# Starting counts and wait targets of the mixing-weight setup semaphore and the finished-pair semaphore

A Trainium2 kernel in raw Bass, reviewed for correctness before it was run.

## The reference

~~~python
import numpy as np
import jax
import jax.numpy as jnp
def _softmax(x, axis=-1):
    return jax.nn.softmax(x, axis=axis)
def _gelu(x):
    return jax.nn.gelu(x, approximate=True)
def _silu(x):
    return jax.nn.silu(x)
def _sigmoid(x):
    return jax.nn.sigmoid(x)
def _layernorm(x, axis=-1, eps=1e-5):
    m = jnp.mean(x, axis=axis, keepdims=True)
    v = jnp.var(x, axis=axis, keepdims=True)
    return (x - m) / jnp.sqrt(v + eps)
def _scatter_add(tgt, idx, src, axis=0):
    return tgt.at[idx].add(src)
def _segment_sum(src, seg, n):
    return jax.ops.segment_sum(src, seg, n)
kernel_name = 'mk_conv_preact_d2_conv_nchw16_0fffe8'
def setup_inputs(seed: int = 0):
    np.random.seed(seed)
    _w = jnp.asarray
    def _rec_inputs():
        import jax
        import jax.numpy as jnp
        _gk = jax.random.key(seed)
        x = -0.000125 + 0.9999 * jax.random.normal(jax.random.fold_in(_gk, 1), (32, 16, 256, 256), jnp.float32)
        return x
    x = _rec_inputs()
    def _L0_conv_setup():
        import jax, jax.numpy as jnp
        from jax import lax
        import numpy as np
        ACTBIT = 8
        B, CIN, COUT, H, W, K = (32, 16, 16, 256, 256, 3)
        key = jax.random.key(seed)
        k1, k2, k3, k4 = jax.random.split(key, 4)
        x = jax.random.normal(k1, (B, CIN, H, W), dtype=jnp.float32)
        weight_int8 = jnp.round(jnp.clip(jax.random.normal(k2, (COUT, CIN, K, K)) * 40.0, -127.0, 127.0)).astype(jnp.float32)
        delta = jax.random.randint(k3, (COUT,), -8, -4).astype(jnp.float32)
        scale_weight = jnp.exp2(delta).astype(jnp.float32)
        bias = jax.random.normal(k4, (COUT,), dtype=jnp.float32)
        return {'x': x, 'weight_int8': weight_int8, 'scale_weight': scale_weight, 'bias': bias}
    _L0_conv_all = _L0_conv_setup()
    _L0_conv_in = {k: v for k, v in _L0_conv_all.items() if k in ('weight_int8', 'scale_weight', 'bias', )}
    del _L0_conv_all
    def _L1_conv_setup():
        import jax, jax.numpy as jnp
        import numpy as np
        from jax import lax
        K = 3
        P = 1
        _CONV_PAD = K - 1 - P
        def _rconv(a, w):
            return lax.conv_general_dilated(a, w, window_strides=(1, 1), padding=[(_CONV_PAD, _CONV_PAD), (_CONV_PAD, _CONV_PAD)], dimension_numbers=('NCHW', 'OIHW', 'NCHW'))
        key = jax.random.key(seed)
        k1, k2, k3, k4, k5 = jax.random.split(key, 5)
        N, C_IN, C_OUT, H, W = (8, 16, 16, 512, 512)
        x = jax.random.normal(k1, (N, C_IN, H, W), dtype=jnp.float32)
        scale = 1.0 / np.sqrt(C_IN * K * K)
        w_real = jax.random.normal(k2, (C_IN, C_OUT, K, K), dtype=jnp.float32) * scale
        w_imag = jax.random.normal(k3, (C_IN, C_OUT, K, K), dtype=jnp.float32) * scale
        b_real = jax.random.normal(k4, (C_OUT,), dtype=jnp.float32) * scale
        b_imag = jax.random.normal(k5, (C_OUT,), dtype=jnp.float32) * scale
        return {'x': x, 'w_real': w_real, 'w_imag': w_imag, 'b_real': b_real, 'b_imag': b_imag}
    _L1_conv_all = _L1_conv_setup()
    _L1_conv_in = {k: v for k, v in _L1_conv_all.items() if k in ('w_real', 'w_imag', 'b_real', 'b_imag', )}
    del _L1_conv_all
    return {
        "x": x,
        "L0_conv_weight_int8": _L0_conv_in["weight_int8"],
        "L0_conv_scale_weight": _L0_conv_in["scale_weight"],
        "L0_conv_bias": _L0_conv_in["bias"],
        "L1_conv_w_real": _L1_conv_in["w_real"],
        "L1_conv_w_imag": _L1_conv_in["w_imag"],
        "L1_conv_b_real": _L1_conv_in["b_real"],
        "L1_conv_b_imag": _L1_conv_in["b_imag"],
    }
def reference(x, L0_conv_weight_int8, L0_conv_scale_weight, L0_conv_bias, L1_conv_w_real, L1_conv_w_imag, L1_conv_b_real, L1_conv_b_imag):
    import jax
    import jax.numpy as jnp
    def _L0_conv_ref(x, weight_int8, scale_weight, bias):
        import jax, jax.numpy as jnp
        from jax import lax
        import numpy as np
        ACTBIT = 8
        B, CIN, COUT, H, W, K = (32, 16, 16, 256, 256, 3)
        n = 2.0 ** (ACTBIT - 1) - 1.0
        x_cl = jnp.transpose(x, (0, 2, 3, 1))
        scale_input = jnp.max(jnp.abs(x_cl)) / 2.0 ** (ACTBIT - 1)
        x_q = jnp.round(jnp.clip(x_cl / scale_input, -n, n))
        w_hwio = jnp.transpose(weight_int8, (2, 3, 1, 0))
        acc = lax.conv_general_dilated(x_q, w_hwio, window_strides=(1, 1), padding=((1, 1), (1, 1)), dimension_numbers=('NHWC', 'HWIO', 'NHWC'))
        out = acc * (scale_input * scale_weight) + bias
        return jnp.transpose(out, (0, 3, 1, 2))
    def _L1_conv_ref(x, w_real, w_imag, b_real, b_imag):
        import jax, jax.numpy as jnp
        import numpy as np
        from jax import lax
        K = 3
        P = 1
        _CONV_PAD = K - 1 - P
        def _rconv(a, w):
            return lax.conv_general_dilated(a, w, window_strides=(1, 1), padding=[(_CONV_PAD, _CONV_PAD), (_CONV_PAD, _CONV_PAD)], dimension_numbers=('NCHW', 'OIHW', 'NCHW'))
        X = jnp.fft.rfftn(x, axes=(-2, -1), norm='backward')
        Xr, Xi = (jnp.real(X), jnp.imag(X))
        wr = jnp.transpose(jnp.flip(w_real, axis=(-2, -1)), (1, 0, 2, 3))
        wi = jnp.transpose(jnp.flip(w_imag, axis=(-2, -1)), (1, 0, 2, 3))
        Yr = _rconv(Xr, wr) - _rconv(Xi, wi) + b_real[:, None, None]
        Yi = _rconv(Xr, wi) + _rconv(Xi, wr) + b_imag[:, None, None]
        Y = lax.complex(Yr, Yi)
        return jnp.fft.irfftn(Y, axes=(-2, -1), norm='backward')
    def _gn(v, G=8, eps=1e-5):
        B_, C_, H_, W_ = v.shape
        g = v.reshape(B_, G, C_ // G, H_, W_)
        m = jnp.mean(g, axis=(2, 3, 4), keepdims=True)
        s = jnp.var(g, axis=(2, 3, 4), keepdims=True)
        return ((g - m) / jnp.sqrt(s + eps)).reshape(v.shape)
    def _ln_c(v, eps=1e-6):
        m = jnp.mean(v, axis=1, keepdims=True)
        s = jnp.var(v, axis=1, keepdims=True)
        return (v - m) / jnp.sqrt(s + eps)
    def _ln_t(v, eps=1e-5):
        m = jnp.mean(v, axis=-1, keepdims=True)
        s = jnp.var(v, axis=-1, keepdims=True)
        return (v - m) / jnp.sqrt(s + eps)
    def _to_tokens(v):
        B_, C_, H_, W_ = v.shape
        return v.reshape(B_, C_, H_ * W_).transpose(0, 2, 1)
    def _from_tokens(t, like):
        B_, C_, H_, W_ = like.shape
        return t.transpose(0, 2, 1).reshape(B_, C_, H_, W_)
    x = x + _L0_conv_ref(_gn(x), L0_conv_weight_int8, L0_conv_scale_weight, L0_conv_bias)
    x = x + _L1_conv_ref(_gn(x), L1_conv_w_real, L1_conv_w_imag, L1_conv_b_real, L1_conv_b_imag)
    return x
_drawn_inputs = setup_inputs
def setup_inputs(seed=0):
    import zlib
    import numpy as np
    out = dict(_drawn_inputs(seed))
    spreads = {}
    factors = {}
    for name, (base, spread) in spreads.items():
        noise = np.random.default_rng([zlib.crc32(name.encode()), seed]).standard_normal(out[name].shape)
        drawn = base * np.exp(spread * noise) if base else spread * noise
        out[name] = jnp.asarray(drawn.astype(out[name].dtype))
    for name, factor in factors.items():
        out[name] = (out[name] * factor).astype(out[name].dtype)
    return out
~~~

## The kernel before

This version passed the check below.

Parts that the change does not touch are left out, as marked.

~~~python
from contextlib import ExitStack
import numpy as np
import concourse.bass as bass
from concourse import mybir
B, C, N = 32, 16, 256
R = 8
HB = N // R
QU = 4
QB = HB // QU
PAIRS = HB // 2
QP = PAIRS // QU
P = R * C
EPS = 1e-5
WSCALE = 64.0
MAGIC = 1.5 * 2.0 ** 23
LEVELS = 128.0
CLIP = 127.0
TAPS = 9
NV = 3
MASKS = 6 + R + 6
MIXES = {(0, 0): (0, 0, 1), (1, 0): (0, 1, 1), (2, 0): (1, 2, 1),
         (0, 1): (1, 0, 1), (1, 1): (1, 1, 1), (2, 1): (0, 2, -1)}
LINE_TERMS = [(1, 0, 0, 0, -1), (2, 1, 0, 1, -1), (2, 0, 1, 0, -1), (1, 1, 1, 1, 1)]
BOUNDARY_LINKS = 16
# ... lines 25 to 81 left out
class Tally:
    def __init__(self, engine, sem):
        self.engine, self.sem, self.base, self.n = engine, sem, 0, 0
    def start(self, base):
        self.base, self.n = base, 0
    def link(self, instruction):
        instruction.then_inc(self.sem, 1)
        self.n += 1
        self.engine.wait_ge(self.sem, self.base + self.n)
def build(nc, x, weight_int8, scale_weight, bias0, w_real, w_imag, b_real, b_imag, out, samples=B):
    fp32, bf16, f16 = mybir.dt.float32, mybir.dt.bfloat16, mybir.dt.float16
    ALU, ACT, AX = mybir.AluOpType, mybir.ActivationFunctionType, mybir.AxisListType
# ... lines 94 to 96 left out
    with ctx:
        def sb(name, shape, dt=fp32):
            return ctx.enter_context(nc.sbuf_tensor(name, shape, dt))
        def pb(name, shape):
            return ctx.enter_context(nc.psum_tensor(name, shape, fp32))
        def sem(name):
            return ctx.enter_context(nc.semaphore(name))
# ... lines 104 to 128 left out
        uv_lo = [sb(f"uv_lo{i}", [P, 8, 2, 64], f16) for i in range(2)]
        bn = sb("bn", [P, PAIRS, 6])
        row_q = sb("row_q", [96, QU, N])
        sums = sb("sums", [P, 2, 2, HB])
        sums_s = sb("sums_s", [P, 3, 2, 3, HB])
        images = sb("images", [P, QU, N])
        iuv_hi = sb("iuv_hi", [P, 2, 2, P], f16)
# ... lines 136 to 138 left out
        small = sb("small", [P, 24])
        line_b = [sb(f"line_b{i}", [P, 2, HB]) for i in range(2)]
        norm = [sb(f"norm{i}", [P, 4]) for i in range(2)]
        part_stat, mean_e = small[:, 0:2], small[:, 2:4]
# ... lines 143 to 149 left out
        su = [floats(t) for t in (z_hi[0], z_lo[0], z_hi[1], z_lo[1])] + \
             [floats(t) for t in (uv_hi[0], uv_hi[1], uv_lo[0], uv_lo[1])]
        mix_wave = su[0][:, 0:HB * 12].rearrange("p (h r j) -> p h r j", h=HB, r=4)
        raw = su[1][:, 0:288].rearrange("p (t o a b) -> p t o a b", t=2, o=C, a=3)
        dl_w = su[1][:, 288:576].rearrange("p (t a s o) -> p t a s o", t=2, a=3, s=3)
# ... lines 155 to 166 left out
                        for i in range(2))
        conv_ps = pb("conv_ps", [P, 2, N])
        misc_ps = pb("misc_ps", [P, 512])
        mix_ps = [[pb(f"mix_ps{i}{half}", [P, 8, 64]) for half in range(2)] for i in range(2)]
        fin_ps = [pb(f"fin_ps{i}", [P, 2, 2, N // 2]) for i in range(2)]
        mean_ps = misc_ps[0:96, 0:N]
        iuv_ps = misc_ps[:, 0:384].rearrange("p (w c) -> p w c", w=4)
        line_ps = (misc_ps[0:64, 384:448], conv_ps[64:128, 1, 0:64])
        isum_ps = misc_ps[:, 448:450]
        stat_ps = misc_ps[:, 452:456]
        rows_ps = conv_ps[:, 0, :].rearrange("p (e w) -> p e w", e=2)
        load_s = [[sem(f"load{i}{q}") for q in range(QU)] for i in range(2)]
        halo_s = [sem(f"halo_s{q}") for q in range(QU)]
        store_s, table_s, weight_s = sem("store_s"), sem("table_s"), sem("weight_s")
        p1_dve, p1_act, first_s = sem("p1_dve"), sem("p1_act"), sem("first_s")
        setup_c, setup_p, pads_s, lin_s, w_done = sem("setup_c"), sem("setup_p"), sem("pads_s"), sem("lin_s"), sem("w_done")
        gstat_s, gpe_s, gpow_s, gmax_s, gall_s, scale_s = (sem(n) for n in (
            "gstat_s", "gpe_s", "gpow_s", "gmax_s", "gall_s", "scale_s"))
        scaled_s, rounded_s, quant_s = sem("scaled_s"), sem("rounded_s"), sem("quant_s")
        conv_s, x1_s, bn_s = sem("conv_s"), sem("x1_s"), sem("bn_s")
        fold_s, foldw_s, sums_done = sem("fold_s"), sem("foldw_s"), sem("sums_done")
        mean_s, meanc_s = sem("mean_s"), sem("meanc_s")
        bound_c, meane_s, gmean_s, e_s, gvar_s, veps_s, pow_s, zb_s = (sem(n) for n in (
            "bound_c", "meane_s", "gmean_s", "e_s", "gvar_s", "veps_s", "pow_s", "zb_s"))
        zbar_s, iuv_s, iuvh_s, iuvl_s, img_mm_s, images_s = (sem(n) for n in (
            "zbar_s", "iuv_s", "iuvh_s", "iuvl_s", "img_mm_s", "images_s"))
        linesc_s, line_mm_s, line_b_s = sem("linesc_s"), sem("line_mm_s"), sem("line_b_s")
        z_s, zw_s, hi_s, lo_2 = sem("z_s"), sem("zw_s"), sem("hi_s"), sem("lo_2")
        mix_1, uvh_s, uvl_1, fin_1, done_1 = (sem(n) for n in ("mix_1", "uvh_s", "uvl_1", "fin_1", "done_1"))
        tick_s = sem("tick_s")
        block = ctx.enter_context(nc.Block())
        conv_of = [[j] if j < 8 else [2 * j - 8, 2 * j - 7] if j < 12 else [] for j in range(PAIRS)]
        def quant_of(j):
            return (1, j + 8) if j < 8 else (2, j - 8)
        def periods(engine, period):
            period(-1, 1, False, True, True)
            with engine.Fori(0, SP2 - 1) as i:
                for u in range(2):
                    period(i, u, True, True, True)
            period(SP2 - 1, 0, True, True, False)
            period(SP2 - 1, 1, True, False, False)
        def pair_of(s, u, j):
            return (u, j, PAIRS * s + j) if j < PAIRS else (1 - u, j - PAIRS, PAIRS * s + j)
        def mixes(mix, conv, j):
            return mix if j < PAIRS else conv
        @block.sync
        def _(sp):
            for name, tile in (("wave_w", wave_w[:]), ("row_mean", row_mean[:]), ("spread", spread[:]),
                               ("turn", turn[:]), ("group", group[:]), ("mask", mask[:]),
                               ("wave_h", wave_h[:]), ("mix_wave", mix_wave)):
                sp.dma_start(tile, table[name]).then_inc(table_s, 16)
            sp.wait_ge(pads_s, 1)
            flat0 = weight_int8.rearrange("o i a b -> i o (a b)")
            for r in range(R):
# ... lines 221 to 240 left out
            with sp.Fori(0, SP2) as i:
                for u in range(2):
                    for q in range(QU):
                        sp.wait_ge(p1_dve, (2 * i + u) * QU + q + 1)
                        sp.sem_inc(tick_s, 1)
                        sp.wait_ge(p1_act, (2 * i + u) * QU + q + 1)
                        sp.sem_inc(tick_s, 1)
                        load(2 * i + u, u, q)
            for u in range(2):
                for q in range(QU):
                    sp.wait_ge(p1_dve, (samples + u) * QU + q + 1)
                    sp.sem_inc(tick_s, 1)
                    sp.wait_ge(p1_act, (samples + u) * QU + q + 1)
                    sp.sem_inc(tick_s, 1)
                    load(u, u, q)
            def halo_rows(k, c):
                sp.wait_ge(quant_s, PAIRS * k + QP * (c + 1))
                sp.sem_inc(tick_s, 1)
                lo, hi = QB * c, QB * c + QB
                for dw in range(3):
                    n = min(hi, HB - 1) - lo
                    sp.dma_start(halo[32 * dw:32 * dw + C, lo + 1:lo + 1 + n, :],
                                 quant[P - C:P, lo:lo + n, dw:dw + N]).then_inc(halo_s[c], 16)
                    f = max(lo, 1)
                    sp.dma_start(halo[32 * dw + C:32 * dw + 2 * C, f - 1:hi - 1, :],
                                 quant[0:C, f:hi, dw:dw + N]).then_inc(halo_s[c], 16)
            def period(i, u, mix, conv, ahead):
                s = 2 * i + u
                for q in range(QU):
                    if conv if q < 2 else ahead:
                        k, c = (s + 1, q + 2) if q < 2 else (s + 2, q - 2)
                        if mix or q >= 2:
                            sp.wait_ge(conv_s, PAIRS * (k - 1) + QP * min(c + 2, QU))
                            sp.sem_inc(tick_s, 1)
                        halo_rows(k, c)
                    if mix:
                        sp.wait_ge(done_1, PAIRS * s + QP * (q + 1) + 1)
                        sp.sem_inc(tick_s, 1)
                        dst = out[s].rearrange("c (h r) w -> c r h w", r=R)
                        for r in range(R):
                            sp.dma_start(dst[:, r, QB * q:QB * q + QB, :],
                                         img[u][C * r:C * r + C, QB * q:QB * q + QB, :]).then_inc(store_s, 16)
                        sp.wait_ge(store_s, 16 * R * (QU * s + q + 1))
                        sp.sem_inc(tick_s, 1)
                        if ahead:
                            load(s + 2, u, q)
            for c in range(2):
                halo_rows(0, c)
            periods(sp, period)
        @block.scalar
        def _(act):
            act.sem_inc(p1_act, 8)
            junk = [quant[:, QB * a:QB * a + QB, 1:N + 1] for a in range(4)]
            with act.Fori(0, SP2) as i:
                for u in range(2):
                    k = 2 * i + u
                    first = neg_first[:, bass.ds(k, 1)]
                    for q in range(QU):
                        act.wait_ge(load_s[u][q], 16 * R * (i + 1))
                        act.wait_ge(p1_act, QU * k + q + 7)
                        act.sem_inc(tick_s, 1)
                        if q == 0:
                            nc.scalar.activation(first, img[u][:, 0, 0:1], ACT.Copy, scale=-1.0).then_inc(first_s, 1)
                            act.wait_ge(first_s, k + 1)
                            act.sem_inc(tick_s, 1)
                        rows = img[u][:, QB * q:QB * q + QB, :]
                        nc.scalar.activation(junk[q % 2], rows, ACT.Identity, bias=first,
# ... lines 308 to 310 left out
            def scale_pair(i, u, j):
                k = 2 * i + u
                act.wait_ge(load_s[u][j // QP], 16 * R * (SP2 + i + 1))
                act.wait_ge(rounded_s, PAIRS * k + j)
                act.sem_inc(tick_s, 1)
                nc.scalar.activation(scaled[:], img[u][:, 2 * j:2 * j + 2, :], ACT.Identity,
                                     bias=b0[:, bass.ds(k, 1)], scale=a0[:, bass.ds(k, 1)]).then_inc(scaled_s, 1)
            def z_pair(s, u, j):
                v, j, n = pair_of(s, u, j)
                act.wait_ge(zb_s, s + 1 if v == u else s + 2)
                act.wait_ge(lo_2, 3 * n)
                act.wait_ge(zw_s, 2 * n)
                nc.scalar.activation(z[:], img[v][:, 2 * j:2 * j + 2, :], ACT.Identity,
                                     bias=norm[v][:, 2:3], scale=norm[v][:, 0:1]).then_inc(z_s, 1)
                act.wait_ge(z_s, n + 1)
                act.wait_ge(mix_1, n)
                nc.scalar.activation(z_hi[j % 2][:, 0], z[:], ACT.Copy).then_inc(hi_s, 1)
                for b in range(2):
                    act.wait_ge(zw_s, 2 * n + b + 1)
                    nc.scalar.activation(z_hi[j % 2][:, 1:3, b, :], zw[:], ACT.Copy).then_inc(hi_s, 1)
            def uv_pair(s, u, j):
                _, j, n = pair_of(s, u, j)
                act.wait_ge(mix_1, n + 2)
                act.wait_ge(fin_1, n)
                for half in range(2):
                    nc.scalar.activation(uv_hi[j % 2][:, :, half, :], mix_ps[j % 2][half][:], ACT.Copy,
                                         scale=1.0 / WSCALE).then_inc(uvh_s, 1)
            def period(i, u, mix, conv, ahead):
                s = 2 * i + u
                for j in range(PAIRS):
                    if mixes(mix, conv, j + 2):
                        z_pair(s, u, j + 2)
# ... lines 343 to 361 left out
            periods(act, period)
        @block.gpsimd
        def _(pool):
            pool.wait_ge(table_s, 16 * 8)
            pool.wait_ge(lin_s, 1)
            shape = [P, 6, 4, C]
            t0, t1 = mix_a, mix_b
            def parts(j):
                return lin[:, j][:, :, None, :].to_broadcast(shape)
            with pool.Fori(0, HB) as hb:
                at = [mix_w[:, hb, part].rearrange("p v (m r o) -> p (v m) r o", m=2, r=4) for part in range(2)]
                w6 = [mix_wave[:, bass.ds(hb, 1)].rearrange("p h r j -> p (h r) j")[:, :, j][:, None, :, None]
                      .to_broadcast(shape) for j in range(3)]
                step = [0]
                def link(instruction):
                    step[0] += 1
                    instruction.then_inc(setup_p, 1)
                    pool.wait_ge(setup_p, 6 * hb + step[0])
                pool.wait_ge(w_done, hb)
                link(nc.gpsimd.tensor_tensor(t0, parts(0), w6[0], ALU.mult))
                link(nc.gpsimd.tensor_tensor(t1, parts(1), w6[1], ALU.mult))
                link(nc.gpsimd.tensor_tensor(t0, t0, t1, ALU.add))
                link(nc.gpsimd.tensor_tensor(t1, parts(2), w6[2], ALU.mult))
                link(nc.gpsimd.tensor_tensor(t0, t0, t1, ALU.add))
                link(nc.gpsimd.tensor_copy(at[0], t0))
                nc.gpsimd.tensor_tensor(at[1], t0, at[0], ALU.subtract).then_inc(w_done, 1)
            pool.wait_ge(gpow_s, 1)
            nc.gpsimd.tensor_tensor(p1_u[:, 0:samples], p1_v[:, 0:samples], expo.to_broadcast([P, samples]), ALU.pow).then_inc(gpow_s, 1)
            pool.wait_ge(gmax_s, 1)
            nc.gpsimd.partition_all_reduce(gmax, p1_max, P, bass.bass_isa.ReduceOp.max).then_inc(gall_s, 1)
            def products(s, u, j):
                _, j, n = pair_of(s, u, j)
                for b in range(2):
                    pool.wait_ge(z_s, n + 1)
                    pool.wait_ge(lo_2, 3 * n + 2 + 2 * b)
                    nc.gpsimd.tensor_tensor(zw[:], z[:, b:b + 1, :].to_broadcast([P, 2, N]), wave_w[:],
                                            ALU.mult).then_inc(zw_s, 1)
            def line_products(m):
                pool.wait_ge(fold_s, m + 1)
                pool.wait_ge(sums_done, m)
                nc.gpsimd.tensor_tensor(
                    fold_wave[:], fold[:, None, :, :].to_broadcast([P, 2, 2, N // 2]),
                    wave_w[:, :, None, 0:N // 2].to_broadcast([P, 2, 2, N // 2]), ALU.mult).then_inc(foldw_s, 1)
            def period(i, u, mix, conv, ahead):
                s = 2 * i + u
                for j in range(PAIRS):
                    if mixes(mix, conv, j + 2):
                        products(s, u, j + 2)
                    if conv:
                        for c in conv_of[j]:
                            line_products(PAIRS * (s + 1) + c)
                    if conv and j == 12:
                        pool.wait_ge(veps_s, s + 2)
                        nc.gpsimd.tensor_tensor(norm[1 - u][:, 0:2], g_var, expo.to_broadcast([P, 2]),
                                                ALU.pow).then_inc(pow_s, 1)
            periods(pool, period)
        @block.vector
        def _(dve):
            dve.sem_inc(p1_dve, 8)
            for s0, n0 in ((lo_2, 2), (uvl_1, 1), (done_1, 1)):
                dve.sem_inc(s0, n0)
            setup = Tally(dve, setup_c)
            for tile in (cst[:], su[2], su[3], su[5], quant[:, :, 0:1], quant[:, :, N + 1:N + 2],
                         halo[:, 0, :], halo[:, HB - 1, :], image_w[:], conv0_w[:], su[3][:, 288:416]):
                last = nc.vector.memset(tile, 0.0)
                setup.link(last)
            setup.link(nc.vector.memset(expo, -0.5))
            dve.sem_inc(pads_s, 1)
            dve.wait_ge(table_s, 16 * 8)
            dve.wait_ge(weight_s, 16 * (5 * R + 9 + 6 + 2))
            for w9, dl in ((raw, dl_w), (rawp, dl_wp)):
                for t in range(2):
                    taps = [w9[:, t, :, :, b].rearrange("p o a -> p a o") for b in range(3)]
                    nc.vector.tensor_copy(dl[:, t, :, 0, :], taps[1])
                    nc.vector.tensor_tensor(dl[:, t, :, 1, :], taps[0], taps[2], ALU.add)
                    setup.link(nc.vector.tensor_tensor(dl[:, t, :, 2, :], taps[0], taps[2], ALU.subtract))
            for (v, uv), (fam, t, sign) in MIXES.items():
                m = 2 * v + uv
                own, other = dl_w[:, fam, :, t, :], dl_w[:, 1 - fam, :, t, :]
                nc.vector.tensor_scalar(lin[:, 0, m], own[:, 1], float(sign), None, ALU.mult)
                nc.vector.scalar_tensor_tensor(lin[:, 1, m], own[:, 0], float(sign), own[:, 2], ALU.mult,
                                               ALU.add if sign > 0 else ALU.subtract)
                d = sign if fam == 0 else -sign
                setup.link(nc.vector.scalar_tensor_tensor(lin[:, 2, m], other[:, 0], float(d), other[:, 2],
                                                          ALU.mult, ALU.subtract if d > 0 else ALU.add))
            dve.sem_inc(lin_s, 1)
            mask4 = mask[:, 0:4][:, :, None].to_broadcast([P, 4, C])
            for j in range(3):
# ... lines 450 to 499 left out
            S_ = slice(0, samples)
# ... lines 501 to 505 left out
            setup.link(nc.vector.scalar_tensor_tensor(p1_v[:, S_], p1_v[:, S_], 1.0 / cnt, p1_u[:, S_],
                                                      ALU.mult, ALU.subtract))
            nc.vector.tensor_tensor(p1_m[:, S_], p1_t[:, S_], neg_first[:, S_], ALU.subtract).then_inc(gstat_s, 1)
            dve.wait_ge(gstat_s, 1)
            dve.wait_ge(gpe_s, 1)
# ... lines 511 to 519 left out
            setup.link(nc.vector.tensor_tensor(p1_t[:, S_], p1_t[:, S_], p1_w[:, S_], ALU.subtract))
            setup.link(nc.vector.tensor_tensor(p1_m[:, S_], p1_w[:, S_], p1_m[:, S_], ALU.subtract))
            setup.link(nc.vector.tensor_tensor(p1_t[:, S_], p1_t[:, S_], p1_m[:, S_], ALU.max))
            setup.link(nc.vector.tensor_tensor(p1_t[:, S_], p1_t[:, S_], p1_u[:, S_], ALU.mult))
# ... lines 524 to 532 left out
            def round_pair(k, j, first=False):
                c = j // QP
                if not first:
                    dve.wait_ge(conv_s, PAIRS * (k - 1) + QP * (c + 1))
                    dve.wait_ge(halo_s[c], 96 * k)
                dve.wait_ge(scaled_s, PAIRS * k + j + 1)
                rows = quant[:, 2 * j:2 * j + 2, 1:N + 1]
                nc.vector.tensor_scalar(rows, scaled[:], MAGIC, MAGIC, ALU.add, ALU.subtract).then_inc(rounded_s, 1)
                dve.wait_ge(rounded_s, PAIRS * k + j + 1)
                nc.vector.tensor_scalar(rows, rows, CLIP, -CLIP, ALU.min, ALU.max).then_inc(quant_s, 1)
            def split_z(s, u, j):
                _, j, n = pair_of(s, u, j)
                dve.wait_ge(hi_s, 3 * n + 1)
                nc.vector.tensor_tensor(z_lo[j % 2][:, 0], z[:], z_hi[j % 2][:, 0], ALU.subtract).then_inc(lo_2, 1)
                for b in range(2):
                    dve.wait_ge(hi_s, 3 * n + 2 + b)
                    nc.vector.tensor_tensor(z_lo[j % 2][:, 1:3, b, :], zw[:], z_hi[j % 2][:, 1:3, b, :],
                                            ALU.subtract).then_inc(lo_2, 1)
            def split_uv(s, u, j):
                _, j, n = pair_of(s, u, j)
                for half in range(2):
                    dve.wait_ge(uvh_s, 2 * n + half + 1)
                    last = nc.vector.scalar_tensor_tensor(
                        uv_lo[j % 2][:, :, half, :], mix_ps[j % 2][half][:], 1.0 / WSCALE,
                        uv_hi[j % 2][:, :, half, :], ALU.mult, ALU.subtract)
                last.then_inc(uvl_1, 1)
            def sum_lines(k, c):
                dve.wait_ge(foldw_s, PAIRS * k + c + 1)
                for cs in range(2):
                    last = nc.vector.tensor_reduce(
# ... lines 563 to 565 left out
            def layer0_pair(k, u, c):
                m = PAIRS * k + c
                rows = img[u][:, 2 * c:2 * c + 2, :]
                dve.wait_ge(conv_s, m + 1)
                nc.vector.scalar_tensor_tensor(rows, conv_ps[:], out_scale, rows, ALU.mult, ALU.add).then_inc(x1_s, 1)
                dve.wait_ge(x1_s, m + 1)
                nc.vector.bn_stats(bn[:, c, :], rows).then_inc(bn_s, 1)
                if c:
                    sum_lines(k, c - 1)
                dve.wait_ge(foldw_s, m)
                nc.vector.tensor_tensor(fold[:], rows[:, :, 0:N // 2], rows[:, :, N // 2:N],
                                        ALU.subtract).then_inc(fold_s, 1)
            def finish_pair(s, u, j):
                n = PAIRS * s + j
                dve.wait_ge(fin_1, n + 2)
                for b in range(2):
                    hb = 2 * j + b
                    for e in range(2):
                        rows = img[u][:, hb, e:N:2]
                        last = nc.vector.scalar_tensor_tensor(rows, fin_ps[j % 2][:, b, e, :],
                                                              line_b[u][:, e, hb:hb + 1], rows, ALU.add, ALU.add)
                last.then_inc(done_1, 1)
            def statistics(k, u):
                ch = Tally(dve, bound_c)
                ch.base = BOUNDARY_LINKS * k
                dve.wait_ge(bn_s, PAIRS * (k + 1))
                dve.sem_inc(tick_s, 1)
                ch.link(nc.vector.bn_aggr(part_stat, bn[:].rearrange("p a b -> p (a b)")))
                nc.vector.tensor_tensor(mean_e[:, 0:1], part_stat[:, 0:1], bias2[:, 0:1], ALU.add).then_inc(meane_s, 1)
                dve.wait_ge(meane_s, k + 1)
                dve.wait_ge(gmean_s, k + 1)
                ch.link(nc.vector.tensor_copy(g_mean, stat_ps[:, 0:2]))
                ch.link(nc.vector.tensor_tensor(diff, mean_e[:, 0:1], g_mean[:, 0:1], ALU.subtract))
                nc.vector.scalar_tensor_tensor(mean_e[:, 1:2], diff, diff, part_stat[:, 1:2],
                                               ALU.mult, ALU.add).then_inc(e_s, 1)
                dve.wait_ge(gvar_s, k + 1)
                nc.vector.tensor_scalar(g_var, stat_ps[:, 2:4], EPS, None, ALU.add).then_inc(veps_s, 1)
                ch.link(nc.vector.tensor_tensor(z_tmp, bias2, g_mean, ALU.subtract))
                dve.wait_ge(pow_s, k + 1)
                ch.link(nc.vector.tensor_tensor(z_tmp, z_tmp, norm[u][:, 0:2], ALU.mult))
# ... lines 606 to 608 left out
            def row_means(k, u, ch):
# ... lines 610 to 613 left out
                add(one, 1, one, ALU.add)
                add(c_, 2, c_, ALU.subtract)
                ch.link(add(s_, 2, s_, ALU.subtract))
                add(one, 2, one, ALU.add)
                ch.link(add(c_, 1, s_, ALU.subtract))
                ch.link(add(s_, 1, c_, ALU.add))
                add(one, 3, one, ALU.add)
                ch.link(add(c_, 3, s_, ALU.add))
                ch.link(add(s_, 3, c_, ALU.subtract))
                ch.link(nc.vector.tensor_scalar(row_q[:, 1, :], row_q[:, 0, :], norm[u][0:96, 1:2],
                                                norm[u][0:96, 3:4], ALU.mult, ALU.add))
# ... lines 625 to 632 left out
                last.then_inc(zbar_s, 1)
                sum_lines(k, PAIRS - 1)
                dve.wait_ge(sums_done, PAIRS * (k + 1))
                dve.wait_ge(line_mm_s, k)
                ch.link(nc.vector.tensor_scalar(sums_s[:, 0, :, 0:2, :], sums[:], norm[u][:, 0:1], 1.0 / N,
                                                ALU.mult, ALU.mult))
                ch.link(nc.vector.tensor_copy(sums_s[:, 0, :, 2, :], sums_s[:, 0, :, 0, :]))
                for j in range(2):
                    for cs in range(2):
                        last = nc.vector.tensor_tensor(
                            sums_s[:, 1 + j, cs], sums_s[:, 0, cs],
                            wave_h[:, j:j + 1, :].to_broadcast([P, 3, HB]), ALU.mult)
                last.then_inc(linesc_s, 1)
                return ch
# ... lines 647 to 656 left out
            def split_images(k):
                dve.wait_ge(iuvh_s, k + 1)
                nc.vector.tensor_tensor(iuv_lo[:].rearrange("p e v c -> p (e v) c")[:, :, 0:96], iuv_ps,
                                        iuv_hi[:].rearrange("p e v c -> p (e v) c")[:, :, 0:96],
                                        ALU.subtract).then_inc(iuvl_s, 1)
            def images_out(k, ch):
                dve.wait_ge(img_mm_s, k + 1)
# ... lines 664 to 674 left out
            def period(i, u, mix, conv, ahead):
                s = 2 * i + u
                ch = None
                for j in range(PAIRS):
                    if mixes(mix, conv, j + 2):
                        split_z(s, u, j + 2)
# ... lines 681 to 684 left out
                            layer0_pair(s + 1, 1 - u, c)
                    if mix:
                        finish_pair(s, u, j)
                    if conv if j < 8 else ahead:
                        d, jq = quant_of(j)
                        round_pair(s + d, jq, not mix and d == 1)
                    if conv and j == 12:
                        ch = statistics(s + 1, 1 - u)
                    if conv and j == 13:
                        row_means(s + 1, 1 - u, ch)
                    if conv and j == 15:
                        line_bias(s + 1, 1 - u)
                        split_images(s + 1)
                if conv:
                    images_out(s + 1, ch)
            dve.wait_ge(w_done, HB)
            setup.link(nc.vector.memset(images[:], 0.0))
            for j in range(8):
                round_pair(0, j, True)
            periods(dve, period)
        @block.tensor
        def _(pe):
            pe.sem_inc(mix_1, 1)
            pe.sem_inc(fin_1, 1)
            pe.wait_ge(table_s, 16 * 8)
            pe.wait_ge(gstat_s, 1)
            nc.tensor.matmul(misc_ps[:, 0:samples], group[:, 0, :], p1_m[:, 0:samples], start=True,
                             stop=True).then_inc(gpe_s, 1)
            pe.wait_ge(gstat_s, 2)
            nc.tensor.matmul(misc_ps[:, 32:32 + samples], group[:, 0, :], p1_m[:, 0:samples], start=True,
                             stop=True).then_inc(gpe_s, 1)
            def mix_pair(s, u, j):
                _, j, n = pair_of(s, u, j)
                pe.wait_ge(lo_2, 3 * n + 5)
                pe.wait_ge(uvl_1, n)
                hi, lo = z_hi[j % 2], z_lo[j % 2]
                for b in range(2):
                    for e in range(2):
                        terms = [(src, part, v) for v in range(NV) for src, part in ((hi, 0), (hi, 1), (lo, 0))]
                        for i, (src, part, v) in enumerate(terms):
                            for half in range(2):
                                rows = slice(64 * half, 64 * half + 64)
                                at = 4 * b + 2 * e
                                last = nc.tensor.matmul(
                                    mix_ps[j % 2][half][:, at:at + 2, :], src[rows, v, b, e:N:2],
                                    mix_w[rows, 2 * j + b, part, v, :], start=i == 0, stop=i == len(terms) - 1)
                last.then_inc(mix_1, 1)
            def turned(out_ps, e, hi, lo, pick, first, last_one):
                ident, t_hi, t_lo = turn[:, 0, :], turn[:, 1 + 2 * e, :], turn[:, 2 + 2 * e, :]
                seq = [(pick(hi, e, 0), ident), (pick(lo, e, 0), ident), (pick(hi, 1 - e, 1), t_hi),
                       (pick(hi, 1 - e, 1), t_lo), (pick(lo, 1 - e, 1), t_hi)]
                for i, (a, b) in enumerate(seq):
                    got = nc.tensor.matmul(out_ps, a, b, start=first and i == 0, stop=last_one and i == 4)
                return got
            def finish_pair(s, u, j):
                n = PAIRS * s + j
                pe.wait_ge(uvl_1, n + 2)
                pe.wait_ge(done_1, n)
                if j == 0:
                    pe.wait_ge(images_s, s + 1)
                for b in range(2):
                    out_ps = fin_ps[j % 2]
                    hb = 2 * j + b
                    nc.tensor.matmul(out_ps[:, b, :, :], spread[:, hb % QB, :], images[:, hb // QB, :],
                                     start=True, stop=False)
                    for e in range(2):
                        last = turned(out_ps[:, b, e, :], e, uv_hi[j % 2], uv_lo[j % 2],
                                      lambda t, par, uv: t[:, 4 * b + 2 * par + uv, :, :].rearrange("p a c -> p (a c)"),
                                      False, e == 1)
                last.then_inc(fin_1, 1)
            def conv_pair(k, c):
                m = PAIRS * k + c
                q = c // QP
                pe.wait_ge(quant_s, PAIRS * k + QP * (q + 1))
                pe.wait_ge(halo_s[q], 96 * (k + 1))
                pe.wait_ge(halo_s[min(q + 1, QU - 1)], 96 * (k + 1))
                pe.wait_ge(x1_s, m)
                if c == 0:
                    pe.wait_ge(images_s, k)
                for dw in range(3):
                    nc.tensor.matmul(conv_ps[:], conv0_w[:, dw, :], quant[:, 2 * c:2 * c + 2, dw:dw + N],
# ... lines 766 to 768 left out
            def row_mean_quarter(k, u, q):
                pe.wait_ge(x1_s, PAIRS * k + QP * (q + 1))
                pe.wait_ge(meanc_s, QU * k + q)
                if q == 0:
                    pe.wait_ge(line_b_s, 2 * k)
                    pe.wait_ge(iuvl_s, k)
                for b in range(QB):
                    last = nc.tensor.matmul(mean_ps, row_mean[:, b, :], img[u][:, QB * q + b, :], start=b == 0,
                                            stop=b == QB - 1)
                last.then_inc(mean_s, 1)
            def group_stats(k):
                pe.wait_ge(meanc_s, QU * (k + 1))
                for sem_in, col, sem_out in ((meane_s, 0, gmean_s), (e_s, 1, gvar_s)):
                    pe.wait_ge(sem_in, k + 1)
                    for layout in range(2):
                        at = 2 * col + layout
                        last = nc.tensor.matmul(stat_ps[:, at:at + 1], group[:, layout, :], mean_e[:, col:col + 1],
                                                start=True, stop=True)
                    last.then_inc(sem_out, 1)
            def image_mixes(k, u):
                pe.wait_ge(zbar_s, k + 1)
                pe.wait_ge(veps_s, k + 1)
                for e in range(2):
                    for v in range(NV):
# ... lines 793 to 798 left out
                last.then_inc(iuv_s, 1)
                pe.wait_ge(linesc_s, k + 1)
                pe.sem_inc(tick_s, 1)
                for half in range(2):
                    rows = slice(64 * half, 64 * half + 64)
# ... lines 804 to 809 left out
            def image_rows(k):
                pe.wait_ge(iuvl_s, k + 1)
                for e in range(2):
                    last = turned(rows_ps[:, e, :], e, iuv_hi, iuv_lo, lambda t, par, uv: t[:, par, uv, :], True, True)
                last.then_inc(img_mm_s, 1)
            def period(i, u, mix, conv, ahead):
                s = 2 * i + u
                for j in range(PAIRS):
                    if conv and j in (4, 8, 10, 12):
                        row_mean_quarter(s + 1, 1 - u, (4, 8, 10, 12).index(j))
                    if mixes(mix, conv, j + 1):
                        mix_pair(s, u, j + 1)
                    if conv:
                        for c in conv_of[j]:
                            conv_pair(s + 1, c)
                    if mix:
                        finish_pair(s, u, j)
                    if conv and j == 12:
                        group_stats(s + 1)
                    if conv and j == 14:
                        image_mixes(s + 1, 1 - u)
                if conv:
                    image_rows(s + 1)
            pe.wait_ge(w_done, HB)
            periods(pe, period)
_INS = ["x", "L0_conv_weight_int8", "L0_conv_scale_weight", "L0_conv_bias", "L1_conv_w_real",
        "L1_conv_w_imag", "L1_conv_b_real", "L1_conv_b_imag"]
def kernel(**inputs):
    import concourse.bacc as bacc
    from concourse.bass_utils import run_bass_kernel_spmd
    nc = bacc.Bacc("TRN2", target_bir_lowering=False, num_devices=1)
    arrays, args = {}, []
    for name in _INS:
        a = np.ascontiguousarray(inputs[name])
        arrays[f"in_{name}"] = a
        args.append(nc.dram_tensor(f"in_{name}", a.shape, mybir.dt.from_np(a.dtype), kind="ExternalInput").ap())
    args.append(nc.dram_tensor("out", (B, C, N, N), mybir.dt.float32, kind="ExternalOutput").ap())
    build(nc, *args)
    r = run_bass_kernel_spmd(nc, [arrays], core_ids=[0])
    return r.results[0]["out"]
~~~

## The change

Two counters are re-based so that no wait inside a hardware loop has a target of zero. The weight-building counter becomes `weights_1` and starts at 1, and the finished-pair counter becomes `done_2` and starts at 2. The vector engine adds both starting counts at the head of its program, and every wait target on the two semaphores rises by one. The ordering among GpSimd, VectorE, TensorE and the SP store queue is meant to stay exactly as it was.

~~~diff
--- before.py
+++ after.py
@@ -178,9 +178,9 @@
         load_s = [[sem(f"load{i}{q}") for q in range(QU)] for i in range(2)]
         halo_s = [sem(f"halo_s{q}") for q in range(QU)]
         store_s, table_s, weight_s = sem("store_s"), sem("table_s"), sem("weight_s")
         p1_dve, p1_act, first_s = sem("p1_dve"), sem("p1_act"), sem("first_s")
-        setup_c, setup_p, pads_s, lin_s, w_done = sem("setup_c"), sem("setup_p"), sem("pads_s"), sem("lin_s"), sem("w_done")
+        setup_c, setup_p, pads_s, lin_s, weights_1 = sem("setup_c"), sem("setup_p"), sem("pads_s"), sem("lin_s"), sem("weights_1")
         gstat_s, gpe_s, gpow_s, gmax_s, gall_s, scale_s = (sem(n) for n in (
             "gstat_s", "gpe_s", "gpow_s", "gmax_s", "gall_s", "scale_s"))
         scaled_s, rounded_s, quant_s = sem("scaled_s"), sem("rounded_s"), sem("quant_s")
         conv_s, x1_s, bn_s = sem("conv_s"), sem("x1_s"), sem("bn_s")
@@ -191,9 +191,9 @@
         zbar_s, iuv_s, iuvh_s, iuvl_s, img_mm_s, images_s = (sem(n) for n in (
             "zbar_s", "iuv_s", "iuvh_s", "iuvl_s", "img_mm_s", "images_s"))
         linesc_s, line_mm_s, line_b_s = sem("linesc_s"), sem("line_mm_s"), sem("line_b_s")
         z_s, zw_s, hi_s, lo_2 = sem("z_s"), sem("zw_s"), sem("hi_s"), sem("lo_2")
-        mix_1, uvh_s, uvl_1, fin_1, done_1 = (sem(n) for n in ("mix_1", "uvh_s", "uvl_1", "fin_1", "done_1"))
+        mix_1, uvh_s, uvl_1, fin_1, done_2 = (sem(n) for n in ("mix_1", "uvh_s", "uvl_1", "fin_1", "done_2"))
         tick_s = sem("tick_s")
         block = ctx.enter_context(nc.Block())
         conv_of = [[j] if j < 8 else [2 * j - 8, 2 * j - 7] if j < 12 else [] for j in range(PAIRS)]
         def quant_of(j):
@@ -273,9 +273,9 @@
                             sp.wait_ge(conv_s, PAIRS * (k - 1) + QP * min(c + 2, QU))
                             sp.sem_inc(tick_s, 1)
                         halo_rows(k, c)
                     if mix:
-                        sp.wait_ge(done_1, PAIRS * s + QP * (q + 1) + 1)
+                        sp.wait_ge(done_2, PAIRS * s + QP * (q + 1) + 2)
                         sp.sem_inc(tick_s, 1)
                         dst = out[s].rearrange("c (h r) w -> c r h w", r=R)
                         for r in range(R):
                             sp.dma_start(dst[:, r, QB * q:QB * q + QB, :],
@@ -376,16 +376,16 @@
                 def link(instruction):
                     step[0] += 1
                     instruction.then_inc(setup_p, 1)
                     pool.wait_ge(setup_p, 6 * hb + step[0])
-                pool.wait_ge(w_done, hb)
+                pool.wait_ge(weights_1, hb + 1)
                 link(nc.gpsimd.tensor_tensor(t0, parts(0), w6[0], ALU.mult))
                 link(nc.gpsimd.tensor_tensor(t1, parts(1), w6[1], ALU.mult))
                 link(nc.gpsimd.tensor_tensor(t0, t0, t1, ALU.add))
                 link(nc.gpsimd.tensor_tensor(t1, parts(2), w6[2], ALU.mult))
                 link(nc.gpsimd.tensor_tensor(t0, t0, t1, ALU.add))
                 link(nc.gpsimd.tensor_copy(at[0], t0))
-                nc.gpsimd.tensor_tensor(at[1], t0, at[0], ALU.subtract).then_inc(w_done, 1)
+                nc.gpsimd.tensor_tensor(at[1], t0, at[0], ALU.subtract).then_inc(weights_1, 1)
             pool.wait_ge(gpow_s, 1)
             nc.gpsimd.tensor_tensor(p1_u[:, 0:samples], p1_v[:, 0:samples], expo.to_broadcast([P, samples]), ALU.pow).then_inc(gpow_s, 1)
             pool.wait_ge(gmax_s, 1)
             nc.gpsimd.partition_all_reduce(gmax, p1_max, P, bass.bass_isa.ReduceOp.max).then_inc(gall_s, 1)
@@ -417,9 +417,10 @@
             periods(pool, period)
         @block.vector
         def _(dve):
             dve.sem_inc(p1_dve, 8)
-            for s0, n0 in ((lo_2, 2), (uvl_1, 1), (done_1, 1)):
+            dve.sem_inc(weights_1, 1)
+            for s0, n0 in ((lo_2, 2), (uvl_1, 1), (done_2, 2)):
                 dve.sem_inc(s0, n0)
             setup = Tally(dve, setup_c)
             for tile in (cst[:], su[2], su[3], su[5], quant[:, :, 0:1], quant[:, :, N + 1:N + 2],
                          halo[:, 0, :], halo[:, HB - 1, :], image_w[:], conv0_w[:], su[3][:, 288:416]):
@@ -583,9 +584,9 @@
                     for e in range(2):
                         rows = img[u][:, hb, e:N:2]
                         last = nc.vector.scalar_tensor_tensor(rows, fin_ps[j % 2][:, b, e, :],
                                                               line_b[u][:, e, hb:hb + 1], rows, ALU.add, ALU.add)
-                last.then_inc(done_1, 1)
+                last.then_inc(done_2, 1)
             def statistics(k, u):
                 ch = Tally(dve, bound_c)
                 ch.base = BOUNDARY_LINKS * k
                 dve.wait_ge(bn_s, PAIRS * (k + 1))
@@ -696,9 +697,9 @@
                         line_bias(s + 1, 1 - u)
                         split_images(s + 1)
                 if conv:
                     images_out(s + 1, ch)
-            dve.wait_ge(w_done, HB)
+            dve.wait_ge(weights_1, HB + 1)
             setup.link(nc.vector.memset(images[:], 0.0))
             for j in range(8):
                 round_pair(0, j, True)
             periods(dve, period)
@@ -738,9 +739,9 @@
                 return got
             def finish_pair(s, u, j):
                 n = PAIRS * s + j
                 pe.wait_ge(uvl_1, n + 2)
-                pe.wait_ge(done_1, n)
+                pe.wait_ge(done_2, n + 1)
                 if j == 0:
                     pe.wait_ge(images_s, s + 1)
                 for b in range(2):
                     out_ps = fin_ps[j % 2]
@@ -829,9 +830,9 @@
                     if conv and j == 14:
                         image_mixes(s + 1, 1 - u)
                 if conv:
                     image_rows(s + 1)
-            pe.wait_ge(w_done, HB)
+            pe.wait_ge(weights_1, HB + 1)
             periods(pe, period)
 _INS = ["x", "L0_conv_weight_int8", "L0_conv_scale_weight", "L0_conv_bias", "L1_conv_w_real",
         "L1_conv_w_imag", "L1_conv_b_real", "L1_conv_b_imag"]
 def kernel(**inputs):
~~~

## The check

The check is the build for the chip, then a run in the instruction-level simulator with its race detector on. The run must end, and the outputs must be finite and agree with the reference within bounds. The ways it can end:

A. it passes
B. a data race: two accesses to the same memory (SBUF, PSUM or DRAM) that nothing orders, a PSUM bank conflict among them
C. a semaphore race: a wait that different increments can meet, or an increment or clear that is not ordered with a wait and can change what the wait sees
D. deadlock or hang: instructions wait on each other for ever, whether the build finds the cycle, the simulator stops, or the run times out
E. NaN or inf turns up in an output or on the way
F. wrong values: finite, but they differ from the reference by more than the check allows
G. a read of memory that was never written or still holds another tile's data, or an access out of bounds
H. the build refuses the kernel: no space, an operand or instruction that the hardware rules do not allow, or a check of the builder such as low-precision accumulation
I. the chip stops the program with an error

## The review, before the run

The change touches no arithmetic, shape or buffer. What can go wrong is an off-by-one on either counter, a missed use, a deadlock on a wait that used to be trivial, or a semaphore race caused by the new increment.

**`weights_1`, counts.** VectorE adds 1 with `dve.sem_inc(weights_1, 1)`. Each of the HB = 32 trips of the GpSimd loop adds 1 on its last `subtract`.
- Trip hb waits with `pool.wait_ge(weights_1, hb + 1)`. That means hb real trips have completed, as `w_done >= hb` meant before.
- This wait protects `t0`, which the previous trip's `subtract` reads and the new trip's first `mult` overwrites. Trip 1 needs 2, which is the seed plus trip 0. Trip 31 needs 32.
- The final value is 33. VectorE and TensorE both wait for `HB + 1` = 33, so all of `mix_w` is written before either enters `periods`.

**`weights_1`, two incrementing engines.** This is the place that deserves the least trust, because `w_done` was incremented by GpSimd alone in the code shown.
- GpSimd cannot increment before its trip-0 wait for 1 is met, and only VectorE's seed can meet that wait.
- GpSimd has also passed `pool.wait_ge(lin_s, 1)`. VectorE raises `lin_s` after the seed in program order.
- The seed is therefore ordered before every GpSimd increment, and no wait can be met by two different sets of increments.
- VectorE and TensorE wait for 33, which needs all 33 increments.

**`weights_1`, deadlock.** The seed is VectorE's second instruction and has no wait in front of it. VectorE waits on the counter only at the end of setup. No cycle appears.

**`done_2`, counts.** The seed is 2, and VectorE adds 1 per `finish_pair`.
- TensorE waits with `pe.wait_ge(done_2, n + 1)`, which is n − 1 real completions. Pair n − 2 has then left `fin_ps[j % 2]`, the buffer pair n rewrites. The old form (seed 1, wait n) gave the same n − 1.
- At n = 0 the target is 1 and at n = 1 it is 2. The seed covers both, and each half of `fin_ps` is then fresh. At n = 2 the target is 3, so pair 0 must be finished.
- SP waits for `PAIRS * s + QP * (q + 1) + 2`, which is the same number of real completions as before. The last store, s = 31 and q = 3, needs 496 + 16 + 2 = 514. The final value is 2 + 512 = 514, so the run can end.

**`done_2`, ordering and deadlock.** VectorE alone increments it, with the seed ahead of any completion.
- VectorE's pair n waits `fin_1 >= n + 2`. With the seed of 1, that means TensorE has completed pair n.
- Through `done_2`, TensorE's pair n needs only VectorE's pair n − 2, so these two waits form no cycle.
- At n = 0 TensorE has already waited `uvl_1 >= 2`, which follows the seed in VectorE's order.
- The prologue `period(-1, 1, False, True, True)` has `mix` false, so no wait on `done_2` with negative s is built.

**Missed uses.** Every shown declaration, seed, increment and wait is renamed: `w_done` in GpSimd, VectorE and TensorE, and `done_1` in SP, VectorE and TensorE. A use in a hidden line would be a Python name error at build time. ScalarE's hidden period is the likeliest place for one. Its visible `z_pair` is ordered behind `zb_s`, which belongs to the boundary chain VectorE runs after its `weights_1` wait, so it needs no wait of its own there.

**Build forms.** `hb + 1` as a loop-variable target matches `i + 1` and `k + 1`, already in use. Multi-count `sem_inc` calls already exist (`p1_dve` by 8, `lo_2` by 2). The number of semaphores is unchanged, and the new names match no visible one.

**Memory, PSUM and numerics.** Bank use, collision ordering, `start` flags and rounding are as in the passing version, since every wait resolves to the same real event.

Chances: A 94%, B 1%, C 2%, D 1%, E 0%, F 0.5%, G 0.5%, H 1%, I 0%.

Forecast: A.

## The result

The version passed the check.

## Why

The change moves starting counts and wait targets together, and each shown wait still stands for the same completed work as in the earlier version, which passed. The run ended with correct values and no race.

**The weight counter.** `dve.sem_inc(weights_1, 1)` runs before any wait on VectorE. GpSimd adds 1 in each of its HB = 32 trips, so the final value is 33.
- Trip hb waits with `pool.wait_ge(weights_1, hb + 1)`, which is the seed plus hb finished trips. That keeps a trip from overwriting `t0` while the previous trip's `subtract` still reads it.
- VectorE and TensorE wait for `HB + 1` = 33, so the last trip is included.
- Without the seed, GpSimd would wait at trip 0 for a count that only its own later code could raise. VectorE and TensorE could then not get past their waits for 33.
- With the end waits left at `HB`, both waits would be met after 31 trips. These waits would no longer order the last write to `mix_w` before its use.

**Two engines raising one counter.** The seed comes from VectorE and the other increments from GpSimd. They cannot be confused, because GpSimd's first increment lies behind its wait for 1, and only the seed can satisfy that wait. `pool.wait_ge(lin_s, 1)` also puts the seed first.

**The finished-pair counter on TensorE.** `pe.wait_ge(done_2, n + 1)` with a seed of 2 means n − 1 finished pairs, so pair n − 2 has left `fin_ps[j % 2]`. Targets 1 and 2, for the first two pairs, are met by the seed. Had the target stayed at `n`, only n − 2 pairs would be assured. This wait would then no longer by itself keep TensorE from writing a buffer that VectorE was still reading; whether `uvl_1` would still order the two depends on VectorE lines that are left out.

**The finished-pair counter on SP.** The first store waits for 0 + 4 + 2 = 6, which is the seed and pairs 0 to 3. The last waits for 496 + 16 + 2 = 514, and the final value is 2 + 512 = 514.
- With `+ 1` kept, a quarter could be stored with its fourth pair unfinished.
- With a seed of 1, the counter would end at 513 and the last wait would hang.

None of these slips was run.

**What the evidence does not settle.** The earlier version had waits with target 0 on both counters (`w_done` at hb = 0, `done_1` at n = 0) and passed. Nothing shown tells what the new base prevents or whether it changes the timing. The left-out lines, ScalarE's period among them, were not traced. For those lines there is only the pass itself: the whole built, ran and met the check.

## On a chip

A chip run would have its own engine timing, and no chip run is shown. The Trainium skill's page "PSUM — Partial Sum Buffer" says the hardware does not arbitrate between two engines on one bank and quadrant, so the reuse of `fin_ps` would rest on the same `done_2` and `fin_1` waits there. By the code, the counts do not depend on timing.

## The review in hindsight

The forecast was right. The deciding step was to turn each target into a number of real completions and compare it with the old form: "which is n − 1 real completions", and 514 against a final value of 514 for the last store. The review also closed the one new hazard, two engines incrementing `weights_1`, by showing that GpSimd cannot add before the seed.

One gap is real but harmless. The review says ScalarE needs no wait on `weights_1` because `z_pair` follows `zb_s`, without naming the buffer at stake. `mix_wave` is a view of `su[0]`, the storage of `z_hi[0]`. GpSimd reads it throughout the weight loop, and `z_pair` later overwrites it. The wait for 33 on VectorE therefore protects that storage too, through the boundary chain. The line that raises `zb_s` is not among those printed, so that step could only be inferred.

## What to carry to other kernels

When a semaphore's starting count changes, subtract the new seed from every wait target and compare the remaining completions with the old ones, at the first trip, the second and the last. Compare the largest target with the seed plus all increments, since a shortfall of one may hang only at the end. If the seed comes from another engine than the later increments, find the wait that puts it first.
